# A change to a kernel

A Trainium2 kernel in raw Bass. Each change is traced through the code before it is run; then its result is given, and at the end why.

## The inputs

The reference program's inputs, by name, type and shape:

~~~text
x: float32 [8, 256, 256]
condB_t: float32 [8]
itok_B_34_63: int32 [8]
fside_Bx16xSxS_0: float32 [8, 16, 256, 256]
mask_Bx1xSxS_bk0: bool [8, 1, 256, 256]
L0_cond_W1: float32 [128, 512]
L0_cond_b1: float32 [512]
L0_cond_W2: float32 [512, 512]
L0_cond_b2: float32 [512]
L0_cond_Wsc: float32 [512, 256]
L0_cond_bsc: float32 [256]
L0_cond_Wsh: float32 [512, 256]
L0_cond_bsh: float32 [256]
L0_cond_gamma: float32 [256, 256]
L0_cond_beta: float32 [256, 256]
L0_cond_W_in: float32 [256, 256]
L0_cond_b_in: float32 [256]
L0_cond_W_out: float32 [256, 256]
L0_cond_b_out: float32 [256]
L1_cond_W_ada: float32 [256, 512]
L1_cond_b_ada: float32 [512]
L1_cond_Wq: float32 [256, 256]
L1_cond_bq: float32 [256]
L1_cond_Wk: float32 [256, 256]
L1_cond_bk: float32 [256]
L1_cond_Wv: float32 [256, 256]
L1_cond_bv: float32 [256]
L1_cond_Wo: float32 [256, 256]
L1_cond_bo: float32 [256]
L1_cond_W1: float32 [256, 1024]
L1_cond_b1: float32 [1024]
L1_cond_W2: float32 [1024, 256]
L1_cond_b2: float32 [256]
L1_cond_g2: float32 [256]
L1_cond_beta2: float32 [256]
~~~

## The kernel

This version passes the check below. Parts that the changes do not touch are left out, as marked.

~~~python
from contextlib import ExitStack
import concourse.bass as bass
from concourse import mybir
F32 = mybir.dt.float32
F32R = mybir.dt.float32r
I32 = mybir.dt.int32
U8 = mybir.dt.uint8
ALU = mybir.AluOpType
ACT = mybir.ActivationFunctionType
P = 128
B, S, D = 8, 256, 256
H, DH = 16, 16
E = 128
HID = 4 * E
FF = 1024
NC = D // P
NF = FF // P
NH = HID // P
GROUPS, GH = 4, 4
EPS = 1e-5
MASKED = -1e30
HUGE = 3e38
MAGIC = 1.5 * 2 ** 23
TURN = 6.283185307179586
# ... lines 25 to 27 left out
ARC = 3.1415925
SEED = 1597463007.0
COLS = {}
# ... lines 31 to 33 left out
NCOL = sum(n for _, n in COLS.values())
C_F0, C_T0, C_O0, C_F1, NCST = range(5)
WAT = {}
# ... lines 37 to 39 left out
NW = sum(k * n for _, k, n in WAT.values())
W_L0 = WAT["q"][0]
CAT = {}
for _name, _k, _n in (("w1", 1, HID), ("w2", NH, HID), ("wsc", NH, D), ("wsh", NH, D), ("wada", NC, 2 * D)):
    CAT[_name] = (sum(k * n for _, k, n in CAT.values()), _k, _n)
NCW = sum(k * n for _, k, n in CAT.values())
R_OUT, R_FF2, NROW = range(3)
HI, LO = range(2)
STACK = ((HI, LO, HI), (HI, HI, LO))
KROWS = 3 * DH
ACT_MOVES = (2, 5, 8, 11, 14)
LAG = 2
EARLY = 5
def moved(b, n):
    if isinstance(n, int) and n < 0:
        b, n = b - 1, n + 16
    by_act = n in ACT_MOVES
    each = len(ACT_MOVES) if by_act else 16 - len(ACT_MOVES)
    return by_act, b * each + sum((m in ACT_MOVES) == by_act for m in range(n + 1))
def head_at(n):
    g, band = divmod(n, GH)
    chunk, odd = divmod(g, 2)
    return 8 * chunk + 2 * band + odd, band, chunk, odd
def hold(engine):
    engine.nop(nofuse=True)
class Chain:
    def __init__(self, sem, per, held=False):
        self.sem, self.per, self.held = sem, per, held
    def start(self, b, at=0):
        self.b, self.at = b, at
        return self
    def link(self, engine, instruction):
        self.at += 1
        assert self.at <= self.per
        instruction.then_inc(self.sem, 1)
        engine.wait_ge(self.sem, self.b * self.per + self.at)
        if self.held:
            hold(engine)
def need(engine, sem, value):
    if not isinstance(value, int) or value > 0:
        engine.wait_ge(sem, value)
def build(nc, x_tok, x_feat, cond_t, step_t, fside, mask, gbT, wmain, wcond, vecs, consts, rows, out):
    with ExitStack() as ctx:
        def sb(name, shape, dt=F32):
            return ctx.enter_context(nc.sbuf_tensor(name, shape, dt))
        def psum(name):
            return ctx.enter_context(nc.psum_tensor(name, [P, 512], F32))
        def sem(name):
            return ctx.enter_context(nc.semaphore(name))
# ... lines 89 to 106 left out
        embh = sb("embh", [P, 3, B])
# ... lines 108 to 112 left out
        ada = sb("ada", [P, 2 * NC, B])
        bq4 = sb("bq4", [P, NC])
        bov = sb("bov", [P, NC])
# ... lines 116 to 132 left out
        parts = nc.dram_tensor("parts", [2, 2, P, NC * S], F32R).ap()
        vpad = sb("vpad", [P, NC, H, 2 * DH])
        m8 = sb("m8", [P, NC * S], U8)
        maskneg = sb("maskneg", [P, NC * S])
# ... lines 137 to 158 left out
        def newton_buffers(name, n):
            return {k: sb(f"{name}_{k}", [P, n], I32 if k in ("h", "s") else F32) for k in "vhsnar"} | {
                "bs": sb(f"{name}_bs", [P, NC, 6]), "ba": sb(f"{name}_ba", [P, NC, 2])}
# ... lines 162 to 164 left out
        context = psum("context")
        M0, M1, M2 = psum("M0"), psum("M1"), psum("M2")
        def W(name):
            at, k, n = WAT[name]
            return w[:, at:at + k * n].rearrange("p (k n) -> p k n", k=k)
        def CW(name):
            at, k, n = CAT[name]
            return cw[:, at:at + k * n].rearrange("p (k n) -> p k n", k=k)
        def col(name, i=0, n=1):
            return vec[:, COLS[name][0] + i:COLS[name][0] + i + n]
        def halves(t):
            return t[:, :].rearrange("p (c n) -> p c n", c=2)
        small_loaded, cond1_loaded, cond_loaded, xall_loaded, layer0_loaded, weights_loaded = map(
            sem, ("small_loaded", "cond1_loaded", "cond_loaded", "xall_loaded", "layer0_loaded", "weights_loaded"))
        scaled = sem("scaled")
        x_loaded, mask_loaded = sem("x_loaded"), sem("mask_loaded")
        bias_loaded = [sem(f"bias_loaded{g}") for g in range(GROUPS)]
        out_stored = sem("out_stored")
        ident_ready, zeros_ready = sem("ident_ready"), sem("zeros_ready")
        st1_ready, st1_done, var1_ready, std1_ready, angle_ready, emb_ready, embt_ready, embs_ready = map(
            sem, ("st1_ready", "st1_done", "var1_ready", "std1_ready", "angle_ready", "emb_ready",
                  "embt_ready", "embs_ready"))
        w1_done, h1_ready, h1t_ready, h1s_ready, w2_done, h2_ready, wsc_done, wada_done, bov_done, setup_ready, bov_ready = map(
            sem, ("w1_done", "h1_ready", "h1t_ready", "h1s_ready", "w2_done", "h2_ready", "wsc_done",
                  "wada_done", "bov_done", "setup_ready", "bov_ready"))
        v_setup = Chain(sem("v_setup"), 64)
        bias_ready, qk_done, smax_done, exp_done, tr_done, pt_dve, pt_act = map(
            sem, ("bias_ready", "qk_done", "smax_done", "exp_done", "tr_done", "pt_dve", "pt_act"))
        pv_done = sem("pv_done")
        xb_ready, y_ready, tanh_ready, hin_ready, win_done, mid_ready = map(
            sem, ("xb_ready", "y_ready", "tanh_ready", "hin_ready", "win_done", "mid_ready"))
        mst_ready, mst_done, seed2, rs2, wout_done, x1_ready = map(
            sem, ("mst_ready", "mst_done", "seed2", "rs2", "wout_done", "x1_ready"))
        seed3, rs3, xn_ready, nt_done, xaT_ready, xres_ready = map(
            sem, ("seed3", "rs3", "xn_ready", "nt_done", "xaT_ready", "xres_ready"))
        q_done, k_done, v_done, hi_ready, lo_ready, parts_stored, stack_loaded0, stack_loaded1, v_ready = map(
            sem, ("q_done", "k_done", "v_done", "hi_ready", "lo_ready", "parts_stored",
                  "stack_loaded0", "stack_loaded1", "v_ready"))
        stack_loaded = (stack_loaded0, stack_loaded1)
        mask_ready, mask_read = sem("mask_ready"), sem("mask_read")
        rinv_ready, rinvx_ready, r_done, r_ready, ctx_ready, wo_done, x2_ready = map(
            sem, ("rinv_ready", "rinvx_ready", "r_done", "r_ready", "ctx_ready", "wo_done", "x2_ready"))
        seed4, rs4, x2b_ready, x2n_ready, n2t_done, hT_ready = map(
            sem, ("seed4", "rs4", "x2b_ready", "x2n_ready", "n2t_done", "hT_ready"))
        ff1_done, u_ready, uth_ready, f_ready, ff2_done, out_ready = map(
            sem, ("ff1_done", "u_ready", "uth_ready", "f_ready", "ff2_done", "out_ready"))
        v_apply, v_ln2a, v_ln2b, v_ln3, v_ln4 = (
            Chain(sem(n), k) for n, k in (("v_apply", 4), ("v_ln2a", 2), ("v_ln2b", 4), ("v_ln3", 4), ("v_ln4", 4)))
        p_rs2, p_rs3, p_rs4 = (Chain(sem(n), 6, True) for n in ("p_rs2", "p_rs3", "p_rs4"))
        def mm(pe, o, lhsT, rhs, start=True, stop=True):
            return nc.tensor.matmul(o, lhsT, rhs, start=start, stop=stop)
        block = ctx.enter_context(nc.Block())
        def turns_of_the_loop(engine, turn):
            turn(-2, False, False, True, False)
            turn(-1, False, True, True, False)
            turn(0, True, True, True, False)
            turn(1, True, True, True, True)
            with engine.Fori(2, B - 2) as b:
                turn(b, True, True, True, True)
            turn(B - 2, True, True, False, True)
            turn(B - 1, True, False, False, True)
            turn(B, False, False, False, True)
        @block.sync
        def _(sp):
# ... lines 229 to 237 left out
            def load_x(b):
                need(sp, xb_ready, b)
                need(sp, v_apply.sem, 4 * b - 3)
                hold(sp)
                sp.dma_start(xf[:, :], x_feat[b, :, :]).then_inc(x_loaded, 16)
                sp.dma_start(xt[:, :], x_tok[b, :, :]).then_inc(x_loaded, 16)
            def load_bias(b, g):
                need(sp, smax_done, 16 * (b - 1) + GH * (g + 1))
                hold(sp)
                sp.dma_start(bias[:, g, :, :], fside[b, g, :, :]).then_inc(bias_loaded[g], 16)
            def restack(b, c):
                need(sp, qk_done, 16 * (b - 1) + 8 * (c + 1))
                hold(sp)
                for i in range(2):
                    for j, part in enumerate(STACK[i]):
                        sp.dma_start(
                            stack[DH * j:DH * (j + 1), i, 8 * c:8 * c + 8, :].bitcast(F32),
                            parts[i, part, :, c * S:(c + 1) * S].rearrange("(h d) s -> d h s", d=DH).bitcast(F32))\
                          .then_inc(stack_loaded[c], 16)
            def turn(b, att, proj, layer0, post):
                if proj:
                    need(sp, mask_ready, b + 1)
                    hold(sp)
                    sp.dma_start(m8[:, :], mask[b + 1, :, :]).then_inc(mask_loaded, 16)
                    load_bias(b + 1, 0)
                    load_bias(b + 1, 1)
                    for c in range(2):
                        need(sp, stack_loaded[c], 96 * b + 96)
                    for i in range(2):
                        sp.wait_ge(hi_ready, 2 * b + 3 + i)
                        sp.wait_ge(lo_ready, 2 * b + 3 + i)
                        hold(sp)
                        sp.dma_start(parts[i, :, :, :].rearrange("a p n -> p a n").bitcast(F32),
                                     qk_part[:, i, :, :].bitcast(F32)).then_inc(parts_stored, 16)
                    sp.wait_ge(parts_stored, 32 * b + 64)
                    restack(b + 1, 0)
                    load_bias(b + 1, 2)
                if layer0 and not (isinstance(b, int) and b == B - 3):
                    load_x(b + 3)
                if proj:
                    load_bias(b + 1, 3)
                    restack(b + 1, 1)
                if post:
                    sp.wait_ge(out_ready, b)
                    hold(sp)
                    sp.dma_start(out[b - 1, :, :], outt[:, :]).then_inc(out_stored, 16)
# ... lines 284 to 296 left out
            sp.wait_ge(out_stored, 16 * B)
        @block.gpsimd
        def _(pool):
            nc.gpsimd.memset(ident[:, :], 0.0).then_inc(zeros_ready, 1)
            nc.gpsimd.memset(mean_of[:, :], 1.0 / P).then_inc(ident_ready, 1)
            nc.gpsimd.memset(vpad[:, :, :, :], 0.0).then_inc(ident_ready, 1)
            pool.wait_ge(zeros_ready, 1)
            nc.gpsimd.affine_select(out=ident[:, :], in_=ident[:, :], compare_op=ALU.not_equal, fill=1.0,
                                    base=0, pattern=[[-1, P]], channel_multiplier=1).then_inc(ident_ready, 1)
            def rsqrt(b, chain, t, n, seeded, done):
                c = chain.start(b)
                pool.wait_ge(seeded, b + 1)
                hold(pool)
                c.link(pool, nc.gpsimd.tensor_scalar(t["n"][:, :], t["v"][:, :], -0.5, None, ALU.mult))
                r = t["s"][:, :].bitcast(F32)
                for i in range(3):
                    for j in range(n):
                        a = nc.gpsimd.tensor_scalar(t["a"][:, j:j + 1], r[:, j:j + 1], r[:, j:j + 1],
                                                    t["n"][:, j:j + 1], ALU.mult, ALU.mult)
                    c.link(pool, a)
                    for j in range(n):
                        a = nc.gpsimd.tensor_scalar(t["r"][:, j:j + 1], t["a"][:, j:j + 1], 1.5,
                                                    r[:, j:j + 1], ALU.add, ALU.mult)
                    if i < 2:
                        c.link(pool, a)
                    r = t["r"][:, :]
                a.then_inc(done, 1)
            def mask_heads(b, g, heads):
                if 0 in heads:
                    pool.wait_ge(bias_loaded[g], 16 * b + 16)
                for i in heads:
                    nc.gpsimd.tensor_tensor(bias[:, g, i, :], bias[:, g, i, :], maskneg[:, :],
                                            ALU.add).then_inc(bias_ready, 1)
            pool.wait_ge(weights_loaded, 32)
            nc.gpsimd.tensor_scalar(W("q"), W("q"), DH ** -0.5, None, ALU.mult).then_inc(scaled, 1)
            nc.gpsimd.tensor_scalar(W("ff2"), W("ff2"), 0.5, None, ALU.mult).then_inc(scaled, 1)
            def turn(b, att, proj, layer0, post):
                n1, n2 = b + 1, b + 2
                if att:
                    for g in (2, 3):
                        mask_heads(b, g, range(GH))
                if post:
                    rsqrt(b - 1, p_rs4, ln4, NC, seed4, rs4)
                if layer0:
                    rsqrt(n2, p_rs2, ln2, 1, seed2, rs2)
                if post:
                    need(pool, out_ready, b - 1)
                    nc.gpsimd.tensor_tensor(halves(x2b), x2[:, :, :],
                                            brow[:, R_FF2, :].unsqueeze(1).to_broadcast([P, NC, D]),
                                            ALU.add).then_inc(x2b_ready, 1)
                if layer0:
                    need(pool, x1_ready, n2)
                    pool.wait_ge(x_loaded, 32 * n2 + 32)
                    nc.gpsimd.tensor_tensor(halves(xb), halves(xt),
                                            brow[:, R_OUT, :].unsqueeze(1).to_broadcast([P, NC, D]),
                                            ALU.add).then_inc(xb_ready, 1)
                if proj:
                    pool.wait_ge(mask_loaded, 16 * n1 + 16)
                    need(pool, bias_ready, 16 * n1)
                    hold(pool)
                    nc.gpsimd.tensor_scalar(maskneg[:, :], m8[:, :], MASKED, None, ALU.mult).then_inc(mask_ready, 1)
                    pool.wait_ge(mask_ready, n1 + 1)
                    mask_heads(n1, 0, range(GH))
                if layer0:
                    rsqrt(n2, p_rs3, ln3, NC, seed3, rs3)
                if proj:
                    mask_heads(n1, 1, range(GH))
            turns_of_the_loop(pool, turn)
        @block.tensor
        def _(pe):
            pe.wait_ge(ident_ready, 3)
            pe.wait_ge(cond1_loaded, 16)
            pe.wait_ge(emb_ready, 1)
            for m in range(NH):
                last = mm(pe, M0[:, m * B:(m + 1) * B], CW("w1")[:, 0, m * P:(m + 1) * P], emb[:, 0, :])
            last.then_inc(w1_done, 1)
            pe.wait_ge(cond_loaded, 16)
            pe.wait_ge(embs_ready, 1)
            for m in range(2 * NC):
                for k in range(NC):
                    last = mm(pe, M2[:, m * B:(m + 1) * B], CW("wada")[:, k, m * P:(m + 1) * P],
                              embh[:, 1 + k, :], k == 0, k == NC - 1)
            last.then_inc(wada_done, 1)
            pe.wait_ge(h1s_ready, 1)
            for m in range(NH):
                for k in range(NH):
                    last = mm(pe, M1[:, m * B:(m + 1) * B], CW("w2")[:, k, m * P:(m + 1) * P], h1[:, k, :],
                              k == 0, k == NH - 1)
            last.then_inc(w2_done, 1)
            pe.wait_ge(h2_ready, 1)
            for j, name in enumerate(("wsc", "wsh")):
                for m in range(NC):
                    for k in range(NH):
                        at = (j * NC + m) * B
                        last = mm(pe, M0[:, at:at + B], CW(name)[:, k, m * P:(m + 1) * P], h2[:, k, :],
                                  k == 0, k == NH - 1)
            last.then_inc(wsc_done, 1)
            pe.wait_ge(st1_ready, 1)
            pe.wait_ge(setup_ready, 1)
            mm(pe, M2[:, 0:2 * B], mean_of[:, :], st1[:, :, :]).then_inc(st1_done, 1)
            pe.wait_ge(layer0_loaded, 32)
            def scores(b, n):
                h, band, c, odd = head_at(n)
                if n % 8 == 0:
                    pe.wait_ge(stack_loaded[c], 96 * b + 96)
                need(pe, smax_done, 16 * b + n - 1)
                for t in range(NC):
                    last = mm(pe, score[n % 2][:, t * S:(t + 1) * S], stack[0:KROWS, 0, h, t * P:(t + 1) * P],
                              stack[0:KROWS, 1, h, :])
                last.then_inc(qk_done, 1)
            def turned_out(b, n):
                by_act, count = moved(b, n)
                need(pe, pt_act if by_act else pt_dve, count)
            def turn_probs(b, n):
                pe.wait_ge(exp_done, 16 * b + n + 1)
                turned_out(b, n - 2)
                for k in range(NC):
                    for t in range(NC):
                        last = nc.tensor.transpose(trans[n % 2][:, k * S + t * P:k * S + (t + 1) * P],
                                                   prob[:, n % 2, t, k * P:(k + 1) * P], ident[:, :])
                last.then_inc(tr_done, 1)
            def values(b, g):
                for n in range(GH * g, GH * (g + 1)):
                    if n + 1 == GH * (g + 1) or moved(0, n)[0] != moved(0, GH * g + GH - 1)[0]:
                        turned_out(b, n)
                pe.wait_ge(v_ready, b + 1)
                if g == 0:
                    need(pe, ctx_ready, b)
                for k in range(NC):
                    for i in range(GH):
                        h, band, c, odd = head_at(GH * g + i)
                        last = mm(pe, context[32 * band:32 * band + 32, c * S:(c + 1) * S], vpad[:, k, h, :],
                                  probT[:, (g % 2) * GH + i, k * S:(k + 1) * S],
                                  k == 0 and odd == 0, k == NC - 1 and odd == 1)
                last.then_inc(pv_done, 1)
            def features_out(bank, name, src):
                for m in range(NC):
                    for k in range(NC):
                        last = mm(pe, bank[:, m * S:(m + 1) * S], W(name)[:, k, m * P:(m + 1) * P], src[:, k, :],
                                  k == 0, k == NC - 1)
                return last
            def tokens_out(bank, name, src, add=None):
                for t in range(NC):
                    for k in range(NC):
                        last = mm(pe, bank[:, t * D:(t + 1) * D], src[:, k, t * P:(t + 1) * P], W(name)[:, k, :],
                                  k == 0, k == NC - 1)
                    if add is not None:
                        for c in range(NC):
                            last = nc.tensor.matmul(bank[:, t * D + c * P:t * D + (c + 1) * P],
                                                    add[:, c, t * P:(t + 1) * P], ident[:, :],
                                                    start=False, stop=True, is_transpose=True,
                                                    skip_group_check=True)
                return last
            def turned(bank, src):
                for c in range(NC):
                    for t in range(NC):
                        last = nc.tensor.transpose(bank[:, c * S + t * P:c * S + (t + 1) * P],
                                                   src[:, t * D + c * P:t * D + (c + 1) * P], ident[:, :])
                return last
            def ff1(b, j, bank):
                pe.wait_ge(hT_ready, 2 * b)
                for i in range(2):
                    m = 2 * j + i
                    for k in range(NC):
                        last = mm(pe, bank[:, i * S:(i + 1) * S], W("ff1")[:, k, m * P:(m + 1) * P], hT[:, k, :],
                                  k == 0, k == NC - 1)
                last.then_inc(ff1_done, 1)
            def ff2(b, t, ks):
                for k in ks:
                    last = mm(pe, M1[:, t * D:(t + 1) * D], fT[:, k, t * P:(t + 1) * P], W("ff2")[:, k, :],
                              k == 0, k == NF - 1)
                return last
            def bov_product():
                pe.wait_ge(weights_loaded, 32)
                pe.wait_ge(small_loaded, 64)
                for m in range(NC):
                    for k in range(NC):
                        last = mm(pe, M1[:, m:m + 1], W("o")[:, k, m * P:(m + 1) * P],
                                  col("bv", k), k == 0, k == NC - 1)
                last.then_inc(bov_done, 1)
            def filler(b, s, att, proj, layer0, post):
                n1, n2 = b + 1, b + 2
                p = s if att else s + EARLY
                if s == 0 and proj and not att:
                    bov_product()
                if s == 1 and att:
                    need(pe, out_ready, b - 1)
                    pe.wait_ge(xaT_ready, 2 * b + 2)
                    tokens_out(M1, "v", xaT).then_inc(v_done, 1)
                if s == 1 and post:
                    need(pe, lo_ready, 2 * b + 2 if att else 0)
                    need(pe, u_ready, 8 * b - 8)
                    pe.wait_ge(rinvx_ready, b)
                    for c in range(NC):
                        for t in range(NC):
                            last = nc.tensor.transpose(
                                M2[:, c * S + t * P:c * S + (t + 1) * P],
                                rinvx[:, t, 8 * c:8 * c + 8, :].rearrange("p h d -> p (h d)"), ident[:, :])
                    last.then_inc(r_done, 1)
                if s == 3 and layer0:
                    pe.wait_ge(hin_ready, 2 * n2 + 1)
                    need(pe, x1_ready, n2)
                    if proj and not att:
                        pe.wait_ge(lo_ready, 2 * n1 + 2)
                    features_out(M0, "in", halves(hin)).then_inc(win_done, 1)
                if s == 4 and post:
# ... lines 503 to 507 left out
                    pe.wait_ge(xres_ready, 2 * b)
                    tokens_out(M1, "o", ctxT, xres).then_inc(wo_done, 1)
                if s == 5 and layer0:
                    pe.wait_ge(mst_ready, n2 + 1)
                    need(pe, lo_ready, 2 * b + 2 if att else 2 * n1 + 2 if proj else 0)
                    need(pe, r_ready, b if post else 0)
                    need(pe, u_ready, 8 * b - 8 if post else 0)
                    mm(pe, M2[:, 0:2], mean_of[:, :], mag[:, :]).then_inc(mst_done, 1)
                if p == 5 and proj:
                    pe.wait_ge(xn_ready, n1 + 1)
                    if layer0 and att:
                        pe.wait_ge(mid_ready, 2 * n2 + 2)
                    turned(M0, xn).then_inc(nt_done, 1)
                if p == 6 and proj:
                    pe.wait_ge(xaT_ready, 2 * n1 + 2)
                    pe.wait_ge(scaled, 2)
                    if layer0 and att:
                        pe.wait_ge(v_ln2b.sem, 4 * n2 + 1)
                    need(pe, lo_ready, 2 * n1)
                    need(pe, r_ready, b)
                    need(pe, u_ready, 8 * b - 8)
                    features_out(M2, "q", xaT).then_inc(q_done, 1)
                if p == 7 and proj:
                    features_out(M0, "k", xaT).then_inc(k_done, 1)
                if s == 8 and post:
                    pe.wait_ge(x2n_ready, b)
                    turned(M1, x2n).then_inc(n2t_done, 1)
                if s == 11 and layer0:
                    pe.wait_ge(hin_ready, 2 * n2 + 2)
# ... lines 537 to 547 left out
                for t, part in {13: ((0, 0),), 14: ((0, 1), (1, 0)), 15: ((1, 1),)}.get(s, ()) if post else ():
# ... lines 549 to 552 left out
                    if s == 15:
                        last.then_inc(ff2_done, 1)
            def turn(b, att, proj, layer0, post):
                for s in range(16):
                    if att:
                        scores(b, s)
                    if s < LAG:
                        if post:
                            turn_probs(b - 1, s - LAG + 16)
                    elif att:
                        turn_probs(b, s - LAG)
                    filler(b, s, att, proj, layer0, post)
                    if s == LAG and post:
                        values(b - 1, GROUPS - 1)
                    if att and s % GH == LAG and s > LAG:
                        values(b, s // GH - 1)
            turns_of_the_loop(pe, turn)
        @block.scalar
        def _(act):
            act.wait_ge(angle_ready, 1)
            nc.scalar.activation(emb[:, :, :], angle[:, :, :], ACT.Sin).then_inc(emb_ready, 1)
            act.wait_ge(emb_ready, 1)
            nc.scalar.activation(embh[:, :, :], emb[:, :, :], ACT.Tanh, scale=0.5).then_inc(embt_ready, 1)
            act.wait_ge(h1_ready, 1)
            nc.scalar.activation(h1t[:, :, :], h1[:, :, :], ACT.Tanh, scale=0.5).then_inc(h1t_ready, 1)
            act.wait_ge(var1_ready, 1)
            nc.scalar.activation(rstd1[:, :], var1[:, :], ACT.Sqrt).then_inc(std1_ready, 1)
            def exps(b, n):
                h = head_at(n)[0]
                act.wait_ge(smax_done, 16 * b + n + 1)
                need(act, tr_done, 16 * b + n - 1)
                if n == 0:
                    need(act, rinv_ready, b)
                for t in range(NC):
                    last = nc.scalar.activation(prob[:, n % 2, t, :], sneg[:, n % 2, t, :], ACT.Exp,
                                                bias=negmax[:, t, h:h + 1], scale=-1.0,
                                                accum_out=rsum[:, t, h:h + 1])
                last.then_inc(exp_done, 1)
            def tanh_of(b, k):
                act.wait_ge(y_ready, 2 * b + 1 + k)
                need(act, hin_ready, 2 * b + k)
                nc.scalar.activation(lnt[:, :], lny[:, :], ACT.Tanh).then_inc(tanh_ready, 1)
            def filler(b, s, att, proj, layer0, post):
                n1, n2 = b + 1, b + 2
                p = s if att else s + EARLY
                if s == 1 and post:
                    act.wait_ge(r_done, b)
                    need(act, ctx_ready, b - 1)
                    nc.scalar.activation(rbc[:, :], M2[:, :], ACT.Copy).then_inc(r_ready, 1)
                if s == 2 and att:
                    act.wait_ge(v_done, b + 1)
                    need(act, pv_done, 4 * b)
                    for odd in range(2):
                        src = M1[:, :].rearrange("p (t h o d) -> p t h o d", t=NC, o=2, d=DH)
                        dst = vpad[:, :, :, odd * DH:(odd + 1) * DH].rearrange("p t (h o) d -> p t h o d", o=2)
                        last = nc.scalar.activation(dst[:, :, :, odd, :], src[:, :, :, odd, :], ACT.Copy)
                    last.then_inc(v_ready, 1)
                if s == 1 and layer0:
                    tanh_of(n2, 0)
                if s == 4 and post:
                    act.wait_ge(wo_done, b)
                    need(act, x2b_ready, b - 1)
                    nc.scalar.activation(x2[:, :, :], halves(M1), ACT.Copy).then_inc(x2_ready, 1)
                if s == 4 and att:
                    act.wait_ge(xaT_ready, 2 * b + 2)
                    act.wait_ge(bov_ready, 1)
                    need(act, wo_done, b)
                    for c in range(NC):
                        nc.scalar.activation(xres[:, c, :], xaT[:, c, :], ACT.Identity,
                                             bias=bov[:, c:c + 1]).then_inc(xres_ready, 1)
                if p == 5 and proj:
                    act.wait_ge(nt_done, n1 + 1)
                    if att:
                        act.wait_ge(v_done, b + 1)
                        act.wait_ge(xres_ready, 2 * b + 2)
                    for c in range(NC):
                        at = ada[:, NC + c, bass.ds(n1, 1)]
                        nc.scalar.activation(xaT[:, c, :], M0[:, c * S:(c + 1) * S], ACT.Identity,
                                             bias=at, scale=ada[:, c, bass.ds(n1, 1)]).then_inc(xaT_ready, 1)
                if s == 3 and layer0:
                    act.wait_ge(win_done, n2 + 1)
                    for m in range(NC):
                        nc.scalar.activation(mid[:, m * S:(m + 1) * S], M0[:, m * S:(m + 1) * S], ACT.Identity,
                                             bias=col("b_in", m)).then_inc(mid_ready, 1)
                if p in (6, 7) and proj:
                    i = p - 6
                    bank = (M2, M0)[i]
                    act.wait_ge((q_done, k_done)[i], n1 + 1)
                    need(act, parts_stored, 32 * n1)
                    need(act, lo_ready, 2 * n1)
                    for c in range(NC):
                        last = nc.scalar.activation(qk_part[:, i, HI, c * S:(c + 1) * S], bank[:, c * S:(c + 1) * S],
                                                    ACT.Identity, bias=bq4[:, c:c + 1] if i == 0 else col("bk", c))
                    last.then_inc(hi_ready, 1)
                if s == 9 and layer0:
                    tanh_of(n2, 1)
                if s == 8 and post:
                    act.wait_ge(n2t_done, b)
                    for c in range(NC):
                        nc.scalar.activation(hT[:, c, :], M1[:, c * S:(c + 1) * S], ACT.Identity,
                                             bias=col("beta2", c), scale=col("g2", c)).then_inc(hT_ready, 1)
                if s in (9, 10, 11, 12) and post:
                    j = s - 9
                    act.wait_ge(ff1_done, 4 * b - 4 + j + 1)
                    bank = (M1, M2)[j % 2]
                    need(act, f_ready, 4 * (b - 1))
                    for i in range(2):
                        m = 2 * j + i
                        nc.scalar.activation(uT[:, m, :], bank[:, i * S:(i + 1) * S], ACT.Identity,
                                             bias=col("ff1", m)).then_inc(u_ready, 1)
                    act.wait_ge(u_ready, 8 * b - 8 + 2 * (j + 1))
                    nc.scalar.activation(uth[:, 2 * j:2 * j + 2, :], uT[:, 2 * j:2 * j + 2, :], ACT.Tanh,
                                         scale=0.5 * 1.702).then_inc(uth_ready, 1)
            def move(b, n):
                act.wait_ge(tr_done, 16 * b + n + 1)
                need(act, pv_done, 4 * b + n // GH - 1)
                nc.scalar.activation(probT[:, n % 8, :], trans[n % 2][:, :], ACT.Copy).then_inc(pt_act, 1)
            def turn(b, att, proj, layer0, post):
                for s in range(16):
                    if att:
                        exps(b, s)
                    if (att if s >= LAG else post) and (s - LAG) % 16 in ACT_MOVES:
                        move(b - (s < LAG), (s - LAG) % 16)
                    filler(b, s, att, proj, layer0, post)
            act.wait_ge(setup_ready, 1)
            turns_of_the_loop(act, turn)
        @block.vector
        def _(dve):
            v = nc.vector
            c = v_setup.start(0)
            dve.wait_ge(small_loaded, 64)
            v.tensor_scalar(tb[:, :], tb[:, :], 5000.0, None, ALU.mult)
            c.link(dve, v.tensor_copy(angle[:, 2, :], tsi[:, :]))
            c.link(dve, v.tensor_scalar(angle[:, 2, :], angle[:, 2, :], 0.01, 4000.0, ALU.mult, ALU.mult))
            v.tensor_scalar(angle[:, 0, :], tb[:, :], cst[:, C_F0:C_F0 + 1], None, ALU.mult)
            v.tensor_scalar(angle[:, 1, :], angle[:, 2, :], cst[:, C_F1:C_F1 + 1], None, ALU.mult)
            c.link(dve, v.tensor_scalar(angle[:, 2, :], angle[:, 2, :], cst[:, C_F1:C_F1 + 1], None, ALU.mult))
            v.tensor_scalar(turns[:, 0, :], angle[:, 0, :], 1 / TURN, cst[:, C_T0:C_T0 + 1], ALU.mult, ALU.add)
            v.tensor_scalar(turns[:, 1, :], angle[:, 1, :], 1 / TURN, None, ALU.mult)
            c.link(dve, v.tensor_scalar(turns[:, 2, :], angle[:, 2, :], 1 / TURN, 0.25, ALU.mult, ALU.add))
            c.link(dve, v.tensor_scalar(turns[:, :, :], turns[:, :, :], MAGIC, None, ALU.add))
            c.link(dve, v.tensor_scalar(turns[:, :, :], turns[:, :, :], MAGIC, None, ALU.subtract))
            for part in (TURN1, TURN2, TURN3):
                c.link(dve, v.scalar_tensor_tensor(out=angle[:, :, :], in0=turns[:, :, :], scalar=-part,
                                                   in1=angle[:, :, :], op0=ALU.mult, op1=ALU.add))
            v.tensor_scalar(angle[:, 0, :], angle[:, 0, :], cst[:, C_O0:C_O0 + 1], None, ALU.add)
            c.link(dve, v.tensor_scalar(angle[:, 2, :], angle[:, 2, :], TURN / 4, None, ALU.add))
            v.tensor_scalar(angle[:, :, :], angle[:, :, :], ARC, -ARC, ALU.min, ALU.max).then_inc(angle_ready, 1)
            def silu(t, x):
                c.link(dve, v.scalar_tensor_tensor(out=x, in0=t, scalar=1.0, in1=x, op0=ALU.add, op1=ALU.mult))
                return v.tensor_scalar(x, x, 0.5, None, ALU.mult)
            def plus_col(o, x, name, n):
                return v.tensor_tensor(o, x, col(name, 0, n).unsqueeze(2).to_broadcast([P, n, B]), ALU.add)
            def small(bank, at, n):
                return bank[:, at * B:(at + n) * B].rearrange("p (m b) -> p m b", b=B)
            dve.wait_ge(w1_done, 1)
            plus_col(h1[:, :, :], small(M0, 0, NH), "b1", NH).then_inc(h1_ready, 1)
            dve.wait_ge(embt_ready, 1)
            c.link(dve, v.scalar_tensor_tensor(out=embh[:, :, :], in0=embh[:, :, :], scalar=1.0,
                                               in1=emb[:, :, :], op0=ALU.add, op1=ALU.mult))
            v.tensor_scalar(embh[:, :, :], embh[:, :, :], 0.5, None, ALU.mult).then_inc(embs_ready, 1)
            dve.wait_ge(h1t_ready, 1)
            silu(h1t[:, :, :], h1[:, :, :]).then_inc(h1s_ready, 1)
            dve.wait_ge(wada_done, 1)
            c.link(dve, plus_col(ada[:, :, :], small(M2, 0, 2 * NC), "ada", 2 * NC))
            v.tensor_scalar(ada[:, 0:NC, :], ada[:, 0:NC, :], 1.0, None, ALU.add)
            v.tensor_scalar(bq4[:, :], col("bq", 0, NC), DH ** -0.5, None, ALU.mult)\
             .then_inc(setup_ready, 1)
            dve.wait_ge(w2_done, 1)
            plus_col(h2[:, :, :], small(M1, 0, NH), "b2", NH).then_inc(h2_ready, 1)
            dve.wait_ge(xall_loaded, 16)
            for i in range(B):
                last = v.bn_stats(bns[:, i, :], xall[:, i, :])
            c.link(dve, last)
            for i in range(B):
                last = v.bn_aggr(bna[:, i, :], bns[:, i, :])
            c.link(dve, last)
            v.tensor_copy(st1[:, 0, :], bna[:, :, 0])
            c.link(dve, v.tensor_tensor(st1[:, 1, :], bna[:, :, 0], bna[:, :, 0], ALU.mult))
            v.tensor_tensor(st1[:, 1, :], st1[:, 1, :], bna[:, :, 1], ALU.add).then_inc(st1_ready, 1)
            dve.wait_ge(wsc_done, 1)
            plus_col(half_sc[:, :, :], small(M0, 0, NC), "bsc", NC)
            c.link(dve, plus_col(half_sh[:, :, :], small(M0, NC, NC), "bsh", NC))
            v.tensor_scalar(half_sc[:, :, :], half_sc[:, :, :], 0.5, None, ALU.mult)
            c.link(dve, v.tensor_scalar(half_sh[:, :, :], half_sh[:, :, :], 0.5, None, ALU.mult))
            dve.wait_ge(st1_done, 1)
            c.link(dve, v.tensor_copy(mean1[:, :], M2[:, 0:B]))
            c.link(dve, v.tensor_tensor(var1[:, :], mean1[:, :], mean1[:, :], ALU.mult))
            c.link(dve, v.scalar_tensor_tensor(out=var1[:, :], in0=var1[:, :], scalar=-1.0, in1=M2[:, B:2 * B],
                                               op0=ALU.mult, op1=ALU.add))
            v.tensor_scalar(var1[:, :], var1[:, :], EPS, None, ALU.add).then_inc(var1_ready, 1)
            dve.wait_ge(std1_ready, 1)
            c.link(dve, v.reciprocal(rstd1[:, :], rstd1[:, :]))
            dve.wait_ge(layer0_loaded, 32)
            def softmax_max(b, n):
                h = head_at(n)[0]
                dve.wait_ge(qk_done, 16 * b + n + 1)
                dve.wait_ge(bias_ready, 16 * b + n + 1)
                need(dve, exp_done, 16 * b + n - 1)
                for t in range(NC):
                    if t == 0:
                        hold(dve)
                    last = v.tensor_tensor_reduce(
                        out=sneg[:, n % 2, t, :], in0=score[n % 2][:, t * S:(t + 1) * S],
                        in1=bias[:, n // GH, n % GH, t * S:(t + 1) * S], scale=-1.0, scalar=HUGE,
                        op0=ALU.add, op1=ALU.min, accum_out=negmax[:, t, h:h + 1])
                last.then_inc(smax_done, 1)
            def probs_out(b, n):
                dve.wait_ge(tr_done, 16 * b + n + 1)
                need(dve, pv_done, 4 * b + n // GH - 1)
                v.tensor_copy(probT[:, n % 8, :], trans[n % 2][:, :]).then_inc(pt_dve, 1)
            def apply(b, k, src, mean, rstd):
                c = v_apply.start(b, 2 * k)
                need(dve, hin_ready, 2 * b + k)
                c.link(dve, v.scalar_tensor_tensor(out=lna[:, :], in0=src, scalar=mean, in1=gb[:, 0, :],
                                                   op0=ALU.subtract, op1=ALU.mult))
                c.link(dve, v.scalar_tensor_tensor(out=lna[:, :], in0=lna[:, :], scalar=rstd, in1=gb[:, 1, :],
                                                   op0=ALU.mult, op1=ALU.add))
                for m in range(NC):
                    last = v.tensor_scalar(lny[:, m * S:(m + 1) * S], lna[:, m * S:(m + 1) * S],
                                           half_sc[:, m, bass.ds(b, 1)], half_sh[:, m, bass.ds(b, 1)],
                                           ALU.mult, ALU.add)
                last.then_inc(y_ready, 1)
            def silu_out(b, k):
                dve.wait_ge(tanh_ready, 2 * b + 1 + k)
                if k == 0:
                    need(dve, wout_done, b)
                else:
                    dve.wait_ge(win_done, b + 1)
                v.scalar_tensor_tensor(out=hin[:, :], in0=lnt[:, :], scalar=1.0, in1=lny[:, :],
                                       op0=ALU.add, op1=ALU.mult).then_inc(hin_ready, 1)
            def seed(b, c, t, seeded):
                c.link(dve, v.tensor_scalar(t["h"][:, :], t["v"][:, :].bitcast(I32), 1, None,
                                            ALU.arith_shift_right))
                v.tensor_scalar(t["s"][:, :], t["h"][:, :], -1.0, SEED, ALU.mult, ALU.add).then_inc(seeded, 1)
            def token_stats(b, chain, t, x, seeded):
                c = chain.start(b)
                for i in range(NC):
                    last = v.bn_stats(t["bs"][:, i, :], x[:, i, :])
                c.link(dve, last)
                hold(dve)
                for i in range(NC):
                    last = v.bn_aggr(t["ba"][:, i, :], t["bs"][:, i, :])
                c.link(dve, last)
                c.link(dve, v.tensor_scalar(t["v"][:, :], t["ba"][:, :, 1], EPS, None, ALU.add))
                seed(b, c, t, seeded)
            def token_norm(o, x, t):
                for i in range(NC):
                    last = v.tensor_scalar(o[:, i * D:(i + 1) * D], x[:, i, :], t["ba"][:, i, 0:1],
                                           t["r"][:, i:i + 1], ALU.subtract, ALU.mult)
                return last
            def before(b, s, att, proj, layer0, post):
                n1, n2 = b + 1, b + 2
                p = s if att else s + EARLY
                if s == 1 and proj and not att:
                    dve.wait_ge(bov_done, 1)
                    v.tensor_tensor(bov[:, :], M1[:, 0:NC], col("bo", 0, NC), ALU.add).then_inc(bov_ready, 1)
                if s == 0 and post:
                    dve.wait_ge(exp_done, 16 * b)
                    v.reciprocal(rinv[:, :, :], rsum[:, :, :]).then_inc(rinv_ready, 1)
                    dve.wait_ge(rinv_ready, b)
                    need(dve, r_done, b - 1)
                    v.tensor_copy(rinvx[:, :, :, :], rinv[:, :, :].unsqueeze(3).to_broadcast([P, NC, H, DH]))\
                     .then_inc(rinvx_ready, 1)
                if s == 2 and layer0:
                    silu_out(n2, 0)
                if s == 5 and post:
                    dve.wait_ge(x2_ready, b)
                    token_stats(b - 1, v_ln4, ln4, x2, seed4)
                if p in (7, 8) and proj:
                    i = p - 7
                    dve.wait_ge(hi_ready, 2 * n1 + 1 + i)
                    need(dve, parts_stored, 32 * n1)
                    for c in range(NC):
                        at = slice(c * S, (c + 1) * S)
                        last = v.scalar_tensor_tensor(out=qk_part[:, i, LO, at], in0=(M2, M0)[i][:, at],
                                                      scalar=bq4[:, c:c + 1] if i == 0 else col("bk", c),
                                                      in1=qk_part[:, i, HI, at].bitcast(F32),
                                                      op0=ALU.add, op1=ALU.subtract)
                    last.then_inc(lo_ready, 1)
                if s == 8 and post:
                    dve.wait_ge(rs4, b)
                    token_norm(x2n, x2, ln4).then_inc(x2n_ready, 1)
                if s == 8 and layer0:
                    dve.wait_ge(rs2, n2 + 1)
                    apply(n2, 1, mid[:, :], mst2[:, 0:1], ln2["r"][:, 0:1])
                if s == 10 and layer0:
                    silu_out(n2, 1)
                if s == 12 and layer0:
                    dve.wait_ge(wout_done, n2 + 1)
                    dve.wait_ge(xb_ready, n2 + 1)
                    v.tensor_tensor(x1[:, :, :], halves(M0), halves(xb), ALU.add).then_inc(x1_ready, 1)
                    dve.wait_ge(x1_ready, n2 + 1)
                    token_stats(n2, v_ln3, ln3, x1, seed3)
            def after(b, s, att, proj, layer0, post):
                n1, n2 = b + 1, b + 2
                if s == 2 and post:
                    dve.wait_ge(pv_done, 4 * b)
# ... lines 851 to 885 left out
                if s == 15 and post:
                    dve.wait_ge(ff2_done, b)
                    dve.wait_ge(x2b_ready, b)
                    need(dve, out_stored, 16 * (b - 1))
                    v.tensor_tensor(outt[:, :], M1[:, :], x2b[:, :], ALU.add).then_inc(out_ready, 1)
            def turn(b, att, proj, layer0, post):
                for s in range(16):
                    if att:
                        softmax_max(b, s)
                    before(b, s, att, proj, layer0, post)
                    if (att if s >= LAG else post) and (s - LAG) % 16 not in ACT_MOVES:
                        probs_out(b - (s < LAG), (s - LAG) % 16)
                    after(b, s, att, proj, layer0, post)
            turns_of_the_loop(dve, turn)
def kernel(**inputs):
# ... lines 901 to 904 left out
    def columns(x):
        return x.reshape(-1, P).T
    def rows_of(x):
        return x.reshape(-1, P, x.shape[1]).transpose(1, 0, 2).reshape(P, -1)
# ... lines 909 to 940 left out
    for name, value in arrays.items():
        value = np.ascontiguousarray(value)
        fed[f"in_{name}"] = value
        args.append(nc.dram_tensor(f"in_{name}", value.shape, mybir.dt.from_np(value.dtype),
                                   kind="ExternalInput").ap())
    out = nc.dram_tensor("out", (B, P, NC * D), F32, kind="ExternalOutput").ap()
# ... lines 947 to 950 left out
~~~

## The check

Each version is built for the chip and then run in the instruction-level simulator with its race detector on. The run must end, and the outputs must be finite and agree with the reference within bounds. A version can fail by a data race, a semaphore race, a deadlock, NaN or inf, wrong values, a read of memory that it has not written, or a refusal by the build. The simulator fills memory that was never written with NaN and refuses most reads of bytes that still belong to an earlier tile. The race detector takes semaphore waits and drains, with what follows from them, as order. Queue order serves between TensorE's matmuls and transposes, except in the row-tile case below; on another engine it does not order a compute instruction's write after an earlier compute instruction's read, whatever the distance. It also counts as data races, when nothing orders them, two engines on one PSUM bank and 32-partition quadrant, reads included; two matmuls from different row tiles of one tiling mode into one bank and quadrant; and two Pool instructions in which different Q7 cores both read or both write the same 16 partitions, the cores being counted from each operand's start partition. A wait on an engine's compute instruction covers its earlier compute instructions. Most reads of SBUF or PSUM bytes last written under another tensor's name are refused, padding included.

## Change 1, to the kernel above

~~~diff
--- before.py
+++ after.py
@@ -187,7 +187,7 @@
         w1_done, h1_ready, h1t_ready, h1s_ready, w2_done, h2_ready, wsc_done, wada_done, bov_done, setup_ready, bov_ready = map(
             sem, ("w1_done", "h1_ready", "h1t_ready", "h1s_ready", "w2_done", "h2_ready", "wsc_done",
                   "wada_done", "bov_done", "setup_ready", "bov_ready"))
-        v_setup = Chain(sem("v_setup"), 64)
+        v_setup, v_late = Chain(sem("v_setup"), 64), Chain(sem("v_late"), 1)
         bias_ready, qk_done, smax_done, exp_done, tr_done, pt_dve, pt_act = map(
             sem, ("bias_ready", "qk_done", "smax_done", "exp_done", "tr_done", "pt_dve", "pt_act"))
         pv_done = sem("pv_done")
@@ -330,8 +330,18 @@
             pool.wait_ge(weights_loaded, 32)
             nc.gpsimd.tensor_scalar(W("q"), W("q"), DH ** -0.5, None, ALU.mult).then_inc(scaled, 1)
             nc.gpsimd.tensor_scalar(W("ff2"), W("ff2"), 0.5, None, ALU.mult).then_inc(scaled, 1)
+            def mask_out(b):
+                pool.wait_ge(mask_loaded, 16 * b + 16)
+                need(pool, bias_ready, 16 * b)
+                hold(pool)
+                nc.gpsimd.tensor_scalar(maskneg[:, :], m8[:, :], MASKED, None, ALU.mult).then_inc(mask_ready, 1)
+                pool.wait_ge(mask_ready, b + 1)
             def turn(b, att, proj, layer0, post):
                 n1, n2 = b + 1, b + 2
+                if proj and not att:
+                    mask_out(n1)
+                    for g in (0, 1):
+                        mask_heads(n1, g, range(GH))
                 if att:
                     for g in (2, 3):
                         mask_heads(b, g, range(GH))
@@ -350,16 +360,12 @@
                     nc.gpsimd.tensor_tensor(halves(xb), halves(xt),
                                             brow[:, R_OUT, :].unsqueeze(1).to_broadcast([P, NC, D]),
                                             ALU.add).then_inc(xb_ready, 1)
-                if proj:
-                    pool.wait_ge(mask_loaded, 16 * n1 + 16)
-                    need(pool, bias_ready, 16 * n1)
-                    hold(pool)
-                    nc.gpsimd.tensor_scalar(maskneg[:, :], m8[:, :], MASKED, None, ALU.mult).then_inc(mask_ready, 1)
-                    pool.wait_ge(mask_ready, n1 + 1)
+                if proj and att:
+                    mask_out(n1)
                     mask_heads(n1, 0, range(GH))
                 if layer0:
                     rsqrt(n2, p_rs3, ln3, NC, seed3, rs3)
-                if proj:
+                if proj and att:
                     mask_heads(n1, 1, range(GH))
             turns_of_the_loop(pool, turn)
         @block.tensor
@@ -371,12 +377,6 @@
                 last = mm(pe, M0[:, m * B:(m + 1) * B], CW("w1")[:, 0, m * P:(m + 1) * P], emb[:, 0, :])
             last.then_inc(w1_done, 1)
             pe.wait_ge(cond_loaded, 16)
-            pe.wait_ge(embs_ready, 1)
-            for m in range(2 * NC):
-                for k in range(NC):
-                    last = mm(pe, M2[:, m * B:(m + 1) * B], CW("wada")[:, k, m * P:(m + 1) * P],
-                              embh[:, 1 + k, :], k == 0, k == NC - 1)
-            last.then_inc(wada_done, 1)
             pe.wait_ge(h1s_ready, 1)
             for m in range(NH):
                 for k in range(NH):
@@ -392,8 +392,14 @@
                                   k == 0, k == NH - 1)
             last.then_inc(wsc_done, 1)
             pe.wait_ge(st1_ready, 1)
-            pe.wait_ge(setup_ready, 1)
             mm(pe, M2[:, 0:2 * B], mean_of[:, :], st1[:, :, :]).then_inc(st1_done, 1)
+            pe.wait_ge(embs_ready, 1)
+            pe.wait_ge(h2_ready, 1)
+            for m in range(2 * NC):
+                for k in range(NC):
+                    last = mm(pe, M1[:, m * B:(m + 1) * B], CW("wada")[:, k, m * P:(m + 1) * P],
+                              embh[:, 1 + k, :], k == 0, k == NC - 1)
+            last.then_inc(wada_done, 1)
             pe.wait_ge(layer0_loaded, 32)
             def scores(b, n):
                 h, band, c, odd = head_at(n)
@@ -468,6 +474,7 @@
                 return last
             def bov_product():
                 pe.wait_ge(weights_loaded, 32)
+                pe.wait_ge(setup_ready, 1)
                 pe.wait_ge(small_loaded, 64)
                 for m in range(NC):
                     for k in range(NC):
@@ -621,6 +628,8 @@
                         nc.scalar.activation(xres[:, c, :], xaT[:, c, :], ACT.Identity,
                                              bias=bov[:, c:c + 1]).then_inc(xres_ready, 1)
                 if p == 5 and proj:
+                    if not att:
+                        act.wait_ge(setup_ready, 1)
                     act.wait_ge(nt_done, n1 + 1)
                     if att:
                         act.wait_ge(v_done, b + 1)
@@ -674,7 +683,6 @@
                     if (att if s >= LAG else post) and (s - LAG) % 16 in ACT_MOVES:
                         move(b - (s < LAG), (s - LAG) % 16)
                     filler(b, s, att, proj, layer0, post)
-            act.wait_ge(setup_ready, 1)
             turns_of_the_loop(act, turn)
         @block.vector
         def _(dve):
@@ -713,11 +721,6 @@
             v.tensor_scalar(embh[:, :, :], embh[:, :, :], 0.5, None, ALU.mult).then_inc(embs_ready, 1)
             dve.wait_ge(h1t_ready, 1)
             silu(h1t[:, :, :], h1[:, :, :]).then_inc(h1s_ready, 1)
-            dve.wait_ge(wada_done, 1)
-            c.link(dve, plus_col(ada[:, :, :], small(M2, 0, 2 * NC), "ada", 2 * NC))
-            v.tensor_scalar(ada[:, 0:NC, :], ada[:, 0:NC, :], 1.0, None, ALU.add)
-            v.tensor_scalar(bq4[:, :], col("bq", 0, NC), DH ** -0.5, None, ALU.mult)\
-             .then_inc(setup_ready, 1)
             dve.wait_ge(w2_done, 1)
             plus_col(h2[:, :, :], small(M1, 0, NH), "b2", NH).then_inc(h2_ready, 1)
             dve.wait_ge(xall_loaded, 16)
@@ -744,6 +747,15 @@
             dve.wait_ge(std1_ready, 1)
             c.link(dve, v.reciprocal(rstd1[:, :], rstd1[:, :]))
             dve.wait_ge(layer0_loaded, 32)
+            def late_setup():
+                c = v_late.start(0)
+                dve.wait_ge(wada_done, 1)
+                c.link(dve, plus_col(ada[:, :, :], small(M1, 0, 2 * NC), "ada", 2 * NC))
+                v.tensor_scalar(ada[:, 0:NC, :], ada[:, 0:NC, :], 1.0, None, ALU.add)
+                v.tensor_scalar(bq4[:, :], col("bq", 0, NC), DH ** -0.5, None, ALU.mult)\
+                 .then_inc(setup_ready, 1)
+                dve.wait_ge(bov_done, 1)
+                v.tensor_tensor(bov[:, :], M1[:, 0:NC], col("bo", 0, NC), ALU.add).then_inc(bov_ready, 1)
             def softmax_max(b, n):
                 h = head_at(n)[0]
                 dve.wait_ge(qk_done, 16 * b + n + 1)
@@ -804,9 +816,8 @@
             def before(b, s, att, proj, layer0, post):
                 n1, n2 = b + 1, b + 2
                 p = s if att else s + EARLY
-                if s == 1 and proj and not att:
-                    dve.wait_ge(bov_done, 1)
-                    v.tensor_tensor(bov[:, :], M1[:, 0:NC], col("bo", 0, NC), ALU.add).then_inc(bov_ready, 1)
+                if s == 0 and proj and not att:
+                    late_setup()
                 if s == 0 and post:
                     dve.wait_ge(exp_done, 16 * b)
                     v.reciprocal(rinv[:, :, :], rsum[:, :, :]).then_inc(rinv_ready, 1)
~~~

### Trace

1. Hunks in order:
 - A second Chain `v_late` with per=1 and its own semaphore.
 - Pool: `mask_out(b)` takes the old maskneg code. With proj and not att, masking of groups 0 and 1 moves to the head of the turn. The later places become `proj and att`.
 - PE: the wada block leaves M2 for M1 and moves after the st1 matmul, with waits on `embs_ready` and `h2_ready`. The wait on `setup_ready` before st1 goes.
 - PE: `bov_product` gains `pe.wait_ge(setup_ready, 1)`.
 - ACT: the wait on `setup_ready` moves from before the turns to p == 5 of the turn without att.
 - DVE: the ada and bq4 block leaves the prelude for `late_setup`, run at s == 0 of turn(-1), reading M1. The bov add moves there from s == 1.

2. `v_late`: `late_setup` is called under `s == 0 and proj and not att`. Only turn(-1) has those flags, since turn(-2) and turn(B) have proj False and the others have att True. One link sets at=1, passes `assert self.at <= self.per`, and waits for 0*1+1 = 1. The local `c` does not disturb `silu`, which uses the outer one. `v_setup` loses one link, and its values are counted as the code is written, so the others renumber. About a hundred semaphores stand in the printed lines, under the 256 on the core of the Trainium skill's overview page, of which some are reserved. Closed.

3. Pool, turn(-1): n1 = 0. `mask_out(0)` waits `mask_loaded` 16, skips `bias_ready` 0, writes maskneg and waits `mask_ready` 1. Then groups 0 and 1 wait `bias_loaded[g]` 16 and bring `bias_ready` to 8. Turn(0) first masks groups 2 and 3, reaching 16, then `mask_out(1)` waits 32 and 16. The order of increments is 0, 1, 2, 3 as before, so `softmax_max`'s 16*b+n+1 still names the right head. In a middle trip b=3, `mask_out(4)` waits `bias_ready` 64, all of batch 3's reads of maskneg. The last, turn(6), has proj and att and masks batch 7; turn(7) then does groups 2 and 3. The counts hold.

4. Can the earlier Pool waits close a cycle? In turn(-1) SP issues m8 and bias groups 0 and 1 first: `mask_ready` 0 is skipped, and `smax_done` is asked for 16*(-1)+4*(g+1), at most 0. Before that, SP turn(-2) runs `load_x(1)`, which needs `xb_ready` 1 and `v_apply` 1. Pool gives that xb in turn(-2) with n2=0. Nothing that SP must pass comes from Pool turn(-1), so Pool goes on to the rsqrt calls. No cycle. All these Pool operands start at partition 0, so each core stays on its own partitions.

5. M2 after the lost `setup_ready` wait: who read M2 before st1? Only the removed ada add did. Now st1 is M2's first write. DVE reads it for mean1 and var1 after `st1_done`. The next M2 write, mst in turn(-2), waits `mst_ready` 1, an increment DVE makes in its turns, after those reads. Closed.

6. M1: w2 writes it, DVE reads it into h2 with `h2_ready`, and PE waits `h2_ready` before wada. Weights are covered by the kept `cond_loaded` wait, and embh by `embs_ready`. The 4 groups of 8 columns each finish before the next starts, so the start flag's clearing of the bank's bits, as the Trainium skill's PSUM page describes, harms none.

7. Does anything overwrite M1 before `late_setup` reads it? DVE reads it only after turn(-2). In that turn PE has layer0 alone: `features_out` uses M0, mst uses M2. Uses of M1 for v, o, n2t, ff1 and ff2 need att or post. Lines 537 to 547 at s == 11 are partly left out; the result is taken by DVE as `halves(M0)`. No printed line touches M1.

8. `bov_product` in turn(-1) overwrites M1. Its `setup_ready` wait follows the linked ada add, so the read is over. The DVE bov add waits `bov_done`. Is the next M1 write, v in turn(0) s == 1, after that add? PE in turn(-1) s == 3 waits `lo_ready` 2, made by DVE at s=2 and 3, after s=0. Ordered.

9. Deadlock between the two: PE reaches `bov_product` after turn(-2), needing DVE only to finish turn(-2). DVE's `late_setup` needs `wada_done`, issued in PE's prelude, then raises `setup_ready` before waiting `bov_done`. The prelude on PE no longer needs `setup_ready`, so st1 and `std1_ready` proceed. Weights: Pool already waits for them before its turns, so they cannot hang on a turn. SP lines 229 to 237 are left out; no printed SP line waits on `setup_ready`.

10. ACT enters turn(-2) without `setup_ready`. What did that wait cover? ada and bq4 are used only under proj. `tanh_of` waits `y_ready`. The mid copy reads `col("b_in")`, loaded under `small_loaded`; `win_done` follows PE's `hin_ready` wait, and DVE waited `small_loaded` 64 at its start. The M0 bank's DVE readers are ordered by the same path.

11. ACT in turn(-1) s=0: p is 5, so `setup_ready` comes before xaT's reads of ada, and ACT's queue position carries it to bq4 at s=1. DVE reads bq4 at s=2 after `hi_ready`, which ACT raises after `setup_ready`. xres waits `bov_ready`. PE reaches the s=0 nt transpose after `bov_product`, so `nt_done` follows.

12. DVE's own writes in `late_setup`: the +1 on ada[0:NC] rewrites the sum in place, after the link's wait. `setup_ready` on bq4 covers it, as a wait on an engine's compute instruction covers its earlier compute instructions. Each tensor_tensor there has one PSUM input and vec in SBUF, which the PSUM page allows; `small_loaded` precedes vec. Legal.

13. Same-engine reads after the removed DVE block: h2 waits `w2_done`, and half_sc and half_sh keep their links. Nothing leaned on the removed waits.

14. No fault is found in the printed lines. The riskiest new access is the late read of M1 by the ada add, with PE free to run ahead; `pe.wait_ge(setup_ready, 1)` in `bov_product` closes it. Remaining doubt lies in left-out SP and DVE lines. A pass is forecast.

Verdict before the run: it passes the check (chance of passing: 92 in 100).

### Result

The version passed the check.

## Why change 1 passed

A near version deadlocked:

~~~text
DeadlockException: Deadlock detected!
simulate(): machine quiescent with 27 timeline(s) still parked — deadlock:
  Core 0: ACT waits for DVE, DVE waits for ACT.
  The program has branches, so an instruction said to be still to come may never run.
  Core 0: ACT is stuck at I-2710 (EventSemaphore, just before kernel.py:601): setup_ready (Sem133) is 0 and must be >= 1. DVE I-3678 (TensorScalarPtr, kernel.py:754) would add 1, but comes 32 instructions after I-3625, where DVE is stuck.
[cut]
~~~

From that version to this one:

~~~diff
--- before.py
+++ after.py
@@ -331,5 +331,5 @@
             nc.gpsimd.tensor_scalar(W("q"), W("q"), DH ** -0.5, None, ALU.mult).then_inc(scaled, 1)
             nc.gpsimd.tensor_scalar(W("ff2"), W("ff2"), 0.5, None, ALU.mult).then_inc(scaled, 1)
-            def mask_next(b):
+            def mask_out(b):
                 pool.wait_ge(mask_loaded, 16 * b + 16)
                 need(pool, bias_ready, 16 * b)
@@ -340,5 +340,5 @@
                 n1, n2 = b + 1, b + 2
                 if proj and not att:
-                    mask_next(n1)
+                    mask_out(n1)
                     for g in (0, 1):
                         mask_heads(n1, g, range(GH))
@@ -362,5 +362,5 @@
                                             ALU.add).then_inc(xb_ready, 1)
                 if proj and att:
-                    mask_next(n1)
+                    mask_out(n1)
                     mask_heads(n1, 0, range(GH))
                 if layer0:
@@ -629,4 +629,6 @@
                                              bias=bov[:, c:c + 1]).then_inc(xres_ready, 1)
                 if p == 5 and proj:
+                    if not att:
+                        act.wait_ge(setup_ready, 1)
                     act.wait_ge(nt_done, n1 + 1)
                     if att:
@@ -682,5 +684,4 @@
                         move(b - (s < LAG), (s - LAG) % 16)
                     filler(b, s, att, proj, layer0, post)
-            act.wait_ge(setup_ready, 1)
             turns_of_the_loop(act, turn)
         @block.vector
~~~

The riskiest place is where ACT waits for `setup_ready`. The change moves its producer, the `bq4` instruction, into `late_setup`, which DVE reaches only in turn(-1) at s == 0, after all of turn(-2). In turn(-2), n2 is 0. DVE's `silu_out(n2, 0)` at s == 2 waits `tanh_ready` 1, and ACT gives it in `tanh_of(n2, 0)` at s == 1 of the same turn.

The near version kept `act.wait_ge(setup_ready, 1)` just before `turns_of_the_loop(act, turn)`. ACT could then never issue that tanh, and DVE could not finish turn(-2). The message shows ACT stuck with `setup_ready` at 0, and the increment, DVE I-3678, 32 instructions after I-3625, where DVE is stuck. The line giving DVE's own wait is cut; `tanh_ready` is the likely one.

The passing version waits under `if p == 5 and proj:` and `if not att:`, which is turn(-1), s = 0. ACT has by then issued its turn(-2) work, and the wait still precedes its first reads of `ada` and `bq4`.

The deciding rule comes from the code: an engine must not wait for an increment that its own later instruction has to enable. The old position was safe in the starting kernel, where DVE raised `setup_ready` in its prelude.

On a chip. No chip run of this version is shown, and a pass in the simulator leaves that open.

The trace in hindsight. The wait's new position was found sound in steps 10 and 11: `ada` and `bq4` are read by ACT only under proj, and the wait comes before xaT at s=0.

Step 9 tested a cycle between PE and DVE only; the cycle between ACT and DVE through `tanh_ready`, which the near version met, was not traced, so the reason the wait had to move was missed.

Step 5's claim that DVE makes `mst_ready` and step 7's view of s == 11 rest partly on left-out lines. The pass settles, for the simulator, the doubts of step 14 about left-out SP and DVE lines.

To carry over. When a producer moves from an engine's prelude into its loop, check each waiter left before its own loop: the producer's engine may need that waiter's loop work to reach the increment.
